# A change to a kernel

A Trainium2 kernel in raw Bass. Each change is traced through the code before it is run; then its result is given, and at the end why.

## The inputs

From the reference program:

~~~python
kernel_name = 'mk_xattn_ffn_d1_seqx_r4_7411a9'
~~~

The reference program's inputs, by name, type and shape:

~~~text
x: float32 [2, 512, 256]
ctx_1024: float32 [2, 1024, 256]
L0_xattn_cos: float32 [1024, 32]
L0_xattn_sin: float32 [1024, 32]
L0_xattn_ln_lat_g: float32 [256]
L0_xattn_ln_lat_b: float32 [256]
L0_xattn_ln_ctx_g: float32 [256]
L0_xattn_ln_ctx_b: float32 [256]
L0_xattn_Wq: float32 [256, 1024]
L0_xattn_Wkv: float32 [256, 2048]
L0_xattn_Wo: float32 [1024, 256]
L0_xattn_bo: float32 [256]
L0_ffn_wg: float32 [256, 8]
L0_ffn_W: float32 [8, 256, 256]
L0_ffn_b: float32 [8, 256]
~~~

## The kernel

This version passes the check below. Parts that the changes do not touch are left out, as marked.

~~~python
import concourse.bass as bass
from concourse import mybir
from concourse.alu_op_type import AluOpType as ALU
from contextlib import ExitStack
import math
FP32 = mybir.dt.float32
FP32R = mybir.dt.float32r
BF16 = mybir.dt.bfloat16
ACT = mybir.ActivationFunctionType
AX = mybir.AxisListType
PART = 128
BANK = 512
HEADS, DHEAD = 16, 64
EPS = 1e-5
CLIP = 11.0
SCALE = DHEAD ** -0.5
E_MIN, E_MAX = math.exp(-CLIP), math.exp(CLIP)
def xattn_moe_kernel(nc, x, ctx_1024, cos, sin, lat_g, lat_b, ctx_g, ctx_b, Wq, Wkv, Wo, bo, wg, W, b, out):
    BATCH, N, DIM = x.shape
    S = ctx_1024.shape[1]
    E = wg.shape[1]
    INNER = HEADS * DHEAD
    KT = DIM // PART
    NT = BATCH * N // PART
    NTB = N // PART
    ST = S // PART
    STA = BATCH * ST
    PAIRS = HEADS // 2
    PW = 2 * DHEAD
    PIECES = ST // 2
    CAP = BATCH * N // E
# ... lines 32 to 43 left out
    with es:
        def sb(name, shape, dt=FP32):
            return es.enter_context(nc.sbuf_tensor(name, shape, dt))
        def over(name, shape, place, dt=FP32):
            return nc.alloc_sbuf_tensor_at(name, shape, dt, offset=place)
        def sem(name):
            return es.enter_context(nc.semaphore(name))
# ... lines 51 to 58 left out
        k_stack = sb("k_stack", [PART, BATCH, 2, S], FP32R)
# ... lines 60 to 63 left out
        P_SLOTS = 4
        probs_space = -(-nc.sbuf_base // 32) * 32
        probs = sb("probs", [PART, P_SLOTS, 2, N])
        psum_acc = sb("psum_acc", [PART, BATCH, 2 * N])
        cosT = sb("cosT", [PART, ST, 2, 2, DHEAD // 2])
        sinT = sb("sinT", [PART, ST, 2, 2, DHEAD // 2])
        w_raw = sb("w_raw", [PART, KT, 3, PW])
        wkv_h = sb("wkv_h", [PART, KT, 2, PW], FP32R)
        wkv_l = sb("wkv_l", [PART, KT, 2, PW], FP32R)
        wq_h = sb("wq_h", [PART, KT, PW], FP32R)
        wq_l = sb("wq_l", [PART, KT, PW], FP32R)
        rope_a = sb("rope_a", [PART, 2, 2 * PW])
        rope_b = sb("rope_b", [PART, 2, 2 * PW])
        k_rot = sb("k_rot", [PART, 2, 2 * PW])
        k_nat = sb("k_nat", [PART, 2, 4, 2, DHEAD], FP32R)
        o_raw = sb("o_raw", [PART, BATCH, N])
        den_sb = sb("den_sb", [64, BATCH, N])
        den_t = sb("den_t", [PART, BATCH, 8])
        rden_t = sb("rden_t", [PART, BATCH, 8])
        rden_b = sb("rden_b", [PART, BATCH, N])
        attn_T = sb("attn_T", [PART, PAIRS, BATCH * N])
        wo_sb = sb("wo_sb", [PART, PAIRS, DIM])
        ident = sb("ident", [PART, PART])
        ones = sb("ones", [PART, 32])
        lng = sb("lng", [PART, 4, KT])
# ... lines 89 to 91 left out
        GR = NTB + ST
# ... lines 93 to 128 left out
        psum = es.enter_context(nc.psum_tensor("psum", [PART, 8, BANK], FP32))
        scores = [psum[:, 0:2, :], psum[:, 2:4, :]]
        PROJ = (4, 5)
        o_ps = psum[:, 6, :]
        den_ps = psum[:, 7, :]
        scratch = nc.dram_tensor("rden_scratch", [BATCH, 2 * N], FP32, kind="Internal").ap()
        x_loaded = [sem(f"x_loaded_{half}") for half in range(BATCH)]
        ctx_loaded = [sem(f"ctx_loaded_{half}") for half in range(BATCH)]
        consts_loaded = sem("consts_loaded")
        cs_loaded, tail_loaded, consts_made = sem("cs_loaded"), sem("tail_loaded"), sem("consts_made")
        dve_step = sem("dve_step")
        pool_step = sem("pool_step")
        var_ready, std_ready = sem("var_ready"), sem("std_ready")
        ctx_normed, x_normed = sem("ctx_normed"), sem("x_normed")
        rstd_ready, turned_low_last = sem("rstd_ready"), sem("turned_low_last")
        turned, turned_full, turned_high, turned_low = sem("turned"), sem("turned_full"), sem("turned_high"), sem("turned_low")
        W_turned, W_high, W_low, W_loaded = sem("W_turned"), sem("W_high"), sem("W_low"), sem("W_loaded")
        w_loaded, w_high, w_split = sem("w_loaded"), sem("w_high"), sem("w_split")
        kv_done, kt_done, q_done, q_spread = sem("kv_done"), sem("kt_done"), sem("q_done"), sem("q_spread")
        v_copied, kt_copied, q_copied, q_split = sem("v_copied"), sem("kt_copied"), sem("q_copied"), sem("q_split")
        rope_terms, k_summed, k_high, k_ready = sem("rope_terms"), sem("k_summed"), sem("k_high"), sem("k_ready")
        s_done, exp_done, clipped, summed = sem("s_done"), sem("exp_done"), sem("clipped"), sem("summed")
        av_done, o_copied, den_done, den_copied = sem("av_done"), sem("o_copied"), sem("den_done"), sem("den_copied")
        den_turned, rden_made, rden_stored = sem("den_turned"), sem("rden_made"), sem("rden_stored")
        rden_spread, heads_normed = sem("rden_spread"), sem("heads_normed")
        bias_added = sem("bias_added")
        wo_part_done, wo_part_added = sem("wo_part_done"), sem("wo_part_added")
        wo_done, x1_made, x1n_made = sem("wo_done"), sem("x1_made"), sem("x1n_made")
        x1_turned, x1T_copied, x1T_high, x1T_low = sem("x1_turned"), sem("x1T_copied"), sem("x1T_high"), sem("x1T_low")
        logits_done = sem("logits_done")
        shifted_made, expd_made, mask_made = sem("shifted_made"), sem("expd_made"), sem("mask_made")
        ranks_done, weight_made, weight_turned = sem("ranks_done"), sem("weight_made"), sem("weight_turned")
        weightT_copied, bias_done, tile_made = sem("weightT_copied"), sem("bias_done"), sem("tile_made")
        ffn_done, ffn_added, out_stored = sem("ffn_done"), sem("ffn_added"), sem("out_stored")
        UNITS = 2 * PAIRS
        last_unit = UNITS - 1
        TURNS = KT * (ST // 4 + 1)
        CTX_TURNS = KT * (ST // 4)
        assert CTX_TURNS == PIECES
        TURN_BANKS = (0, 1, 2, 3, 6, 7)
        def above_zero(value):
            return not isinstance(value, int) or value > 0
        def turn_group(half, g):
            t4, k = divmod(g, KT)
            if t4 < ST // 4:
                t0 = half * ST + 4 * t4
                cols = slice(t0 * PART, (t0 + 4) * PART)
                return ctx_n, t0, k, ctxT_h[:, k, cols], ctxT_l[:, k, cols], 2
            t0 = half * NTB
            cols = slice(t0 * PART, (t0 + 4) * PART)
            return x_n, t0, k, xT_h[:, k, cols], xT_l[:, k, cols], 0
        def kv_bank(p):
            return 0 if p == 0 else 1
        block = es.enter_context(nc.Block())
        @block.sync
        def _(sp):
            for half in range(BATCH):
                sp.dma_start(x_sb[:, half * NTB:(half + 1) * NTB, :], x_v[:, half * NTB:(half + 1) * NTB, :]).then_inc(x_loaded[half], 16)
                for h in range(2 * half, 2 * half + 2):
                    sp.dma_start(ctx_n[:, 4 * h:4 * h + 4, :], ctx_v[:, 4 * h:4 * h + 4, :]).then_inc(ctx_loaded[half], 16)
            def count(value):
                return value if isinstance(value, int) else sp.snap(sp.to_reg(value))
            sp.dma_start(w_raw[:, :, 0, :], Wq_v[:, :, 0:PW]).then_inc(w_loaded, 16)
            for c in range(2):
                sp.dma_start(w_raw[:, :, 1 + c, :], Wkv_v[:, :, c, 0:PW]).then_inc(w_loaded, 16)
            for h in range(2):
                sp.dma_start(cosT[:, :, h, 0, :], cos_v).then_inc(cs_loaded, 16)
# ... lines 196 to 201 left out
            def sum_counts(u):
                return count(u - 1), count(u + 1), count(16 * (u + 1))
            def spread_sums(counts, b_):
# ... lines 205 to 213 left out
                for h in range(2):
                    sp.dma_start(rden_b[64 * h:64 * h + 64, b_, :],
                                 scratch[b_:b_ + 1, h * N:(h + 1) * N].broadcast_to([64, N])).then_inc(rden_spread, 16)
            def spread_queries(done, bw):
                for parts, written in ((q_high, q_copied), (q_low, q_split)):
                    sp.wait_ge(written, done)
                    for h in range(2):
                        sp.dma_start(parts[(1 - h) * DHEAD:(2 - h) * DHEAD, bw, h, :].bitcast(FP32),
                                     parts[h * DHEAD:(h + 1) * DHEAD, bw, h, :].bitcast(FP32)).then_inc(q_spread, 16)
            def iteration(i, first=False):
                if not first:
                    sums_1 = sum_counts(2 * i - 1)
                queries_1 = count(4 * i + 4)
                sums_0 = sum_counts(2 * i)
                queries_0 = count(4 * i + 6)
                cols = bass.ds(count((i + 1) * PW), PW)
                sp.dma_start(w_raw[:, :, 0, :], Wq_v[:, :, cols]).then_inc(w_loaded, 16)
                for c in range(2):
                    sp.dma_start(w_raw[:, :, 1 + c, :], Wkv_v[:, :, c, cols]).then_inc(w_loaded, 16)
                spread_queries(queries_1, 1)
                if not first:
                    spread_sums(sums_1, 1)
                spread_queries(queries_0, 0)
                spread_sums(sums_0, 0)
# ... lines 238 to 251 left out
        def _(pool):
            steps = [0]
            def then(ins):
                steps[0] += 1
                ins.then_inc(pool_step, 1)
                pool.wait_ge(pool_step, steps[0])
            then(nc.gpsimd.memset(ident[:, :], 0.0))
            nc.gpsimd.affine_select(out=ident[:, :], in_=ident[:, :], compare_op=ALU.not_equal, fill=1.0, base=0,
                                    pattern=[[-1, PART]], channel_multiplier=1).then_inc(consts_made, 1)
            nc.gpsimd.memset(ones[:, :], 1.0).then_inc(consts_made, 1)
            with nc.allow_non_contiguous_dma(reason="256 values each"):
                for n, v in enumerate((lat_g, lat_b, ctx_g, ctx_b)):
                    pool.dma_start(lng[:, n, :], v.rearrange("(k p) -> p k", p=PART)).then_inc(consts_loaded, 16)
            pool.dma_start(bo_b[:, :], bo.rearrange("(o n) -> o n", o=1).broadcast_to([PART, DIM])).then_inc(consts_loaded, 16)
            one = ones[:, 0:1].unsqueeze(2).unsqueeze(3)
            def split_pair(i):
                pool.wait_ge(w_loaded, 48 * (i + 1))
                if above_zero(i):
                    pool.wait_ge(kv_done, 2 * PIECES * i)
                nc.gpsimd.tensor_tensor(wkv_h[:, :, :, :], w_raw[:, :, 1:3, :], one.broadcast_to([PART, KT, 2, PW]),
                                        ALU.mult).then_inc(w_high, 1)
                nc.gpsimd.tensor_copy(wq_h[:, :, :], w_raw[:, :, 0, :]).then_inc(w_high, 1)
                pool.wait_ge(w_high, 2 * (i + 1))
                nc.gpsimd.tensor_tensor(wkv_l[:, :, :, :], w_raw[:, :, 1:3, :], wkv_h[:, :, :, :].bitcast(FP32),
                                        ALU.subtract).then_inc(w_split, 1)
                nc.gpsimd.tensor_tensor(wq_l[:, :, :], w_raw[:, :, 0, :], wq_h[:, :, :].bitcast(FP32),
                                        ALU.subtract).then_inc(w_split, 1)
            pool.wait_ge(consts_made, 2)
            def low_keys(w, p):
                t = PIECES * w + p
                pool.wait_ge(k_high, t + 1)
                nc.gpsimd.tensor_tensor(k_nat[:, p % 2, :, 1, :], k_rot[:, p % 2, :].rearrange("p (a d) -> p a d", a=4),
                                        k_nat[:, p % 2, :, 0, :].bitcast(FP32), ALU.subtract).then_inc(k_ready, 1)
            def iteration(i):
                for p in range(PIECES):
                    low_keys(2 * i + 1, p)
                split_pair(i + 1)
                for p in range(PIECES):
                    low_keys(2 * i + 2, p)
            def low_turned(half, g):
                _, _, _, high, low, _ = turn_group(half, g)
                n = half * TURNS + g
                pool.wait_ge(turned_high, n + 1)
                nc.gpsimd.tensor_tensor(low, full[:, n % 4, :], high.bitcast(FP32), ALU.subtract).then_inc(turned_low, 1)
            split_pair(0)
            for g in range(TURNS):
                low_turned(0, g)
            nc.gpsimd.memset(ones_b[:, :], 1.0).then_inc(consts_made, 1)
            then(nc.gpsimd.memset(upper_b[:, :], 0.0))
            nc.gpsimd.affine_select(out=upper_b[:, :], in_=upper_b[:, :], compare_op=ALU.is_ge, fill=1.0, base=0,
                                    pattern=[[-1, PART]], channel_multiplier=1).then_inc(consts_made, 1)
            for e in range(E):
                last = nc.gpsimd.memset(rank_w[:, e:e + 1], float(E - e))
            last.then_inc(consts_made, 1)
            for n in range(PIECES):
                low_keys(0, n)
                low_turned(1, n)
            pool.wait_ge(x_normed, 2 * BATCH)
            pool.wait_ge(consts_loaded, 80)
            for t in range(NT):
                last = nc.gpsimd.tensor_tensor(x_sb[:, t, :], x_sb[:, t, :], bo_b[:, :], ALU.add)
            last.then_inc(bias_added, 1)
            iteration(0)
            with pool.Fori(1, PAIRS - 1) as i:
                iteration(i)
            for p in range(PIECES):
                low_keys(last_unit, p)
        @block.scalar
        def _(act):
            def inverse_roots(n, sl):
                act.wait_ge(var_ready, n)
                nc.scalar.activation(std[:, sl], var[:, sl], ACT.Sqrt).then_inc(std_ready, 1)
            def scale_turned(half, g):
                _, _, k, high, _, c = turn_group(half, g)
                n = half * TURNS + g
                act.wait_ge(turned, n + 1)
                if n >= 4:
                    act.wait_ge(turned_low, n - 3)
                nc.scalar.activation(full[:, n % 4, :], psum[:, TURN_BANKS[g], :], ACT.Identity, scale=lng[:, c, k:k + 1],
                                     bias=lng[:, c + 1, k:k + 1]).then_inc(turned_full, 1)
                act.wait_ge(turned_full, n + 1)
                nc.scalar.copy(high, full[:, n % 4, :]).then_inc(turned_high, 1)
            def high_W(g):
                ep, k = divmod(g, KT)
                act.wait_ge(W_turned, g + 1)
                nc.scalar.copy(WT_h[:, k, 2 * ep:2 * ep + 2, :],
                               psum[:, g % 4, :].rearrange("p (e f) -> p e f", e=2)).then_inc(W_high, 1)
            def copy_v(w, bw, p):
                act.wait_ge(kv_done, PIECES * w + p + 1)
                nc.scalar.copy(v_sb[:, bw, 2 * p:2 * p + 2, :],
                               psum[:, PROJ[kv_bank(p)], 2 * PW:4 * PW].rearrange("p (t n) -> p t n", t=2)).then_inc(v_copied, 1)
            def high_keys(w, p):
                t = PIECES * w + p
                act.wait_ge(k_summed, t + 1)
                if above_zero(t - 1):
                    act.wait_ge(kt_done, t - 1)
                nc.scalar.copy(k_nat[:, p % 2, :, 0, :], k_rot[:, p % 2, :].rearrange("p (a d) -> p a d", a=4)).then_inc(k_high, 1)
            def copy_kt(w, bw, p):
                act.wait_ge(kt_done, PIECES * w + p + 1)
                nc.scalar.copy(k_stack[:, bw, :, 2 * p * PART:(2 * p + 2) * PART],
                               psum[:, PROJ[0], :].rearrange("p (h s) -> p h s", h=2)).then_inc(kt_copied, 1)
            def copy_q(w, bw):
                act.wait_ge(q_done, w + 1)
                for h in range(2):
                    rows = slice(h * DHEAD, (h + 1) * DHEAD)
                    nc.scalar.copy(q_high[rows, bw, h, :], psum[rows, PROJ[1], :]).then_inc(q_copied, 1)
            def copy_o(u, b_):
                act.wait_ge(av_done, ST * (u + 1))
                if above_zero(u - 1):
                    act.wait_ge(heads_normed, u - 1)
                nc.scalar.copy(o_raw[:, b_, :], o_ps).then_inc(o_copied, 1)
            def copy_den(u, b_):
                act.wait_ge(den_done, u + 1)
                if above_zero(u - 1):
                    act.wait_ge(den_turned, 32 * (u - 1))
                nc.scalar.copy(den_sb[:, b_, :], den_ps[0:64, :]).then_inc(den_copied, 1)
            def unit(u, b_, before=True, after=True):
                w, bw = u + 1, 1 - b_
                for j in range(ST):
                    c = ST * u + j
                    act.wait_ge(s_done, c + 1)
                    if above_zero(c - P_SLOTS + 1):
                        act.wait_ge(av_done, c - P_SLOTS + 1)
                        jp = (j - P_SLOTS) % ST
                        act.wait_ge(summed, (ST - 1) * (u if j >= P_SLOTS else u - 1) + max(jp, 1))
                    nc.scalar.activation(probs[:, j % P_SLOTS, :, :], scores[j % 2], ACT.Exp, scale=SCALE).then_inc(exp_done, 1)
                    if before and j == 1:
                        copy_o(u - 1, bw)
                    if before and j == 2:
                        copy_den(u - 1, bw)
                    if after:
                        if j == 0:
                            copy_q(w, bw)
                        if 1 <= j < 1 + PIECES:
                            high_keys(w, j - 1)
                        if j < PIECES:
                            copy_v(w, bw, j)
                        if 2 <= j < 2 + PIECES:
                            copy_kt(w, bw, j - 2)
            inverse_roots(1, slice(0, GR))
            inverse_roots(2, slice(0, NTB))
            act.wait_ge(consts_loaded, 80)
            for g in range(TURNS):
                scale_turned(0, g)
            inverse_roots(3, slice(0, GR))
            copy_q(0, 0)
            copy_v(0, 0, 0)
            copy_v(0, 0, 1)
            high_keys(0, 0)
            scale_turned(1, 0)
            copy_kt(0, 0, 0)
            high_keys(0, 1)
            copy_v(0, 0, 2)
            scale_turned(1, 1)
            inverse_roots(4, slice(0, NTB))
            copy_kt(0, 0, 1)
            high_keys(0, 2)
            copy_v(0, 0, 3)
            scale_turned(1, 2)
            high_keys(0, 3)
            scale_turned(1, 3)
            copy_kt(0, 0, 2)
            copy_kt(0, 0, 3)
            for g in range(CTX_TURNS, TURNS):
                scale_turned(1, g)
            unit(0, 0, before=False)
            unit(1, 1)
            with act.Fori(1, PAIRS - 1) as i:
                unit(2 * i, 0)
                unit(2 * i + 1, 1)
            unit(last_unit - 1, 0)
            unit(last_unit, 1, after=False)
            copy_o(last_unit, 1)
            copy_den(last_unit, 1)
            def roots_x1(g):
                inverse_roots(5 + g, slice(g * NTB, (g + 1) * NTB))
            def copy_x1T(g):
                cols = slice(g * N, (g + 1) * N)
                for k in range(KT):
                    act.wait_ge(x1_turned, KT * g + k + 1)
                    nc.scalar.copy(x_1T[:, k, cols], psum[:, 4 + 2 * g + k, :]).then_inc(x1T_copied, 1)
                for k in range(KT):
                    act.wait_ge(x1T_copied, KT * g + k + 1)
                    nc.scalar.copy(x_1Th[:, k, cols], x_1T[:, k, cols]).then_inc(x1T_high, 1)
            def exp_logits(g):
                ts = slice(g * NTB, (g + 1) * NTB)
                act.wait_ge(shifted_made, g + 1)
                nc.scalar.activation(expd[:, ts, :], shifted[:, ts, :], ACT.Exp).then_inc(expd_made, 1)
            def copy_weightT(g):
                act.wait_ge(weight_turned, g + 1)
                nc.scalar.copy(weight_T[:, g * N:(g + 1) * N], psum[0:E, 4 + 2 * g, :]).then_inc(weightT_copied, 1)
            for g in range(E // 2):
                high_W(g)
# ... lines 445 to 455 left out
        def _(dve):
            steps = [0]
            def then(ins):
                steps[0] += 1
                ins.then_inc(dve_step, 1)
                dve.wait_ge(dve_step, steps[0])
            def inverse_std(sl, ready):
                dve.wait_ge(std_ready, ready)
                then(nc.vector.reciprocal(rs_a[:, sl], std[:, sl]))
                then(nc.vector.tensor_tensor(rs_b[:, sl], rs_a[:, sl], rs_a[:, sl], ALU.mult))
                then(nc.vector.tensor_tensor(rs_b[:, sl], rs_b[:, sl], var[:, sl], ALU.mult))
                then(nc.vector.tensor_scalar(rs_b[:, sl], rs_b[:, sl], -0.5, 1.5, ALU.mult, ALU.add))
                nc.vector.tensor_tensor(rstd[:, sl], rs_a[:, sl], rs_b[:, sl], ALU.mult).then_inc(rstd_ready, 1)
                dve.wait_ge(rstd_ready, ready)
            def stats(tiles, at):
                for t in range(tiles.shape[1]):
                    last = nc.vector.bn_stats(bn[:, at + t, :], tiles[:, t, :])
                then(last)
                for t in range(tiles.shape[1]):
                    last = nc.vector.bn_aggr(mv[:, at + t, :], bn[:, at + t, :])
                then(last)
            def add_eps(sl):
                nc.vector.tensor_scalar(var[:, sl], mv[:, sl, 1], EPS, None, ALU.add).then_inc(var_ready, 1)
            def normalise(dst, src, t, at):
                return nc.vector.tensor_scalar(dst[:, t, :], src[:, t, :], mv[:, at + t, 0:1], rstd[:, at + t:at + t + 1],
                                               ALU.subtract, ALU.mult)
            def x_stats(half):
                dve.wait_ge(x_loaded[half], 16)
                stats(x_sb[:, half * NTB:(half + 1) * NTB, :], 0)
            def ctx_stats(half):
                dve.wait_ge(ctx_loaded[half], 32)
                stats(ctx_n[:, half * ST:(half + 1) * ST, :], NTB)
                add_eps(slice(0, GR))
            def normalise_rows(half):
                x0, c0 = half * NTB, half * ST
                inverse_std(slice(0, GR), 2 * half + 1)
                for t in range(NTB):
                    last = normalise(x_n, x_sb, x0 + t, -x0)
                then(last)
                for t in range(ST):
                    normalise(ctx_n, ctx_n, c0 + t, NTB - c0).then_inc(ctx_normed, 1)
            def stats_again(half):
                x0 = half * NTB
                stats(x_n[:, x0:x0 + NTB, :], 0)
                add_eps(slice(0, NTB))
            def normalise_x_again(half):
                x0 = half * NTB
                inverse_std(slice(0, NTB), 2 * half + 2)
                for t in range(NTB):
                    last = normalise(x_n, x_n, x0 + t, -x0)
                last.then_inc(x_normed, 2)
            def low_turned(half, g):
                _, _, _, high, low, _ = turn_group(half, g)
                n = half * TURNS + g
                dve.wait_ge(turned_high, n + 1)
                nc.vector.tensor_tensor(low, full[:, n % 4, :], high.bitcast(FP32), ALU.subtract).then_inc(turned_low_last, 1)
            def rope(w, p):
                t = PIECES * w + p
                src = psum[:, PROJ[kv_bank(p)], 0:2 * PW].rearrange("p (a f c) -> p a f c", f=2, c=DHEAD // 2)
                cosv = cosT[:, 2 * p:2 * p + 2, :, :, :].rearrange("p t h f c -> p (t h) f c")
                sinv = sinT[:, 2 * p:2 * p + 2, :, :, :].rearrange("p t h f c -> p (t h) f c")
                a, bb, kr = rope_a[:, p % 2, :], rope_b[:, p % 2, :], k_rot[:, p % 2, :]
                a4 = a.rearrange("p (a f c) -> p a f c", f=2, c=DHEAD // 2)
                b4 = bb.rearrange("p (a f c) -> p a f c", f=2, c=DHEAD // 2)
                dve.wait_ge(v_copied, t + 1)
                nc.vector.tensor_tensor(a4, src, cosv, ALU.mult).then_inc(rope_terms, 1)
                nc.vector.tensor_tensor(b4, src[:, :, ::-1, :], sinv, ALU.mult).then_inc(rope_terms, 1)
                dve.wait_ge(rope_terms, 2 * (t + 1))
                if above_zero(t - 1):
                    dve.wait_ge(k_ready, t - 1)
                nc.vector.tensor_tensor(kr, a, bb, ALU.add).then_inc(k_summed, 1)
            def split_q(w, bw):
                dve.wait_ge(q_copied, 2 * (w + 1))
                for h in range(2):
                    rows = slice(h * DHEAD, (h + 1) * DHEAD)
                    nc.vector.tensor_tensor(q_low[rows, bw, h, :], psum[rows, PROJ[1], :], q_high[rows, bw, h, :].bitcast(FP32),
                                            ALU.subtract).then_inc(q_split, 1)
            def invert_sums(u, b_):
                dve.wait_ge(den_turned, 32 * (u + 1))
                if above_zero(u - 1):
                    dve.wait_ge(rden_stored, 16 * (u - 1))
                nc.vector.reciprocal(rden_t[:, b_, :], den_t[:, b_, :]).then_inc(rden_made, 1)
            def norm_heads(i, u, b_):
                dve.wait_ge(rden_spread, 32 * (u + 1))
                dve.wait_ge(o_copied, u + 1)
                dst = attn_T[:, bass.ds(i, 1), b_ * N:(b_ + 1) * N].rearrange("p o n -> p (o n)")
                nc.vector.tensor_tensor(dst, o_raw[:, b_, :], rden_b[:, b_, :], ALU.mult).then_inc(heads_normed, 1)
            def add_part(t):
                dve.wait_ge(wo_part_done, t - t % 2 + 2)
                nc.vector.tensor_tensor(x_sb[:, t, :], psum[:, 4 + t // 2, (t % 2) * DIM:(t % 2 + 1) * DIM],
                                        x_sb[:, t, :], ALU.add).then_inc(wo_part_added, 1)
            def unit(i, u, b_, before=1, after=True):
                w, bw = u + 1, 1 - b_
                for j in range(ST):
                    c = ST * u + j
                    chunk = probs[:, j % P_SLOTS, :, :].rearrange("p h n -> p (h n)")
                    dve.wait_ge(exp_done, c + 1)
                    nc.vector.tensor_scalar(chunk, chunk, E_MIN, E_MAX, ALU.max, ALU.min).then_inc(clipped, 1)
                    if j >= 1:
                        dve.wait_ge(clipped, c + 1)
                        if j == 1 and before >= 2:
                            dve.wait_ge(den_done, u - 1)
                        if j >= 2:
                            dve.wait_ge(summed, (ST - 1) * u + j - 1)
                        prev = probs[:, 0, :, :].rearrange("p h n -> p (h n)") if j == 1 else psum_acc[:, b_, :]
                        nc.vector.tensor_tensor(psum_acc[:, b_, :], prev, chunk, ALU.add).then_inc(summed, 1)
                    if j == 1 and before >= 2:
                        norm_heads(i - 1, u - 2, b_)
                    if not after and 5 <= j < 7:
                        add_part(j - 5)
                    if after and j == 0:
                        split_q(w, bw)
                    if after and j < PIECES:
                        rope(w, j)
                    if j == 4 and before >= 1:
                        invert_sums(u - 1, bw)
# ... lines 572 to 600 left out
            def slices(g):
                return slice(g * NTB, (g + 1) * NTB), range(g * NTB, (g + 1) * NTB)
            def x1_stats(g):
                ts, tiles = slices(g)
                for t in tiles:
                    dve.wait_ge(wo_done, t - t % 2 + 2)
                    nc.vector.tensor_tensor(x_1[:, t, :], psum[:, 4 + t // 2, (t % 2) * DIM:(t % 2 + 1) * DIM],
                                            x_sb[:, t, :], ALU.add).then_inc(x1_made, 1)
                dve.wait_ge(x1_made, (g + 1) * NTB)
                stats(x_1[:, ts, :], g * NTB)
                add_eps(ts)
            def x1_normalise(g):
                ts, tiles = slices(g)
                inverse_std(ts, 5 + g)
                for t in tiles:
                    normalise(x_1n, x_1, t, 0).then_inc(x1n_made, 1)
            def low_W(g):
                ep, k = divmod(g, KT)
                dve.wait_ge(W_high, g + 1)
                nc.vector.tensor_tensor(WT_l[:, k, 2 * ep:2 * ep + 2, :], psum[:, g % 4, :].rearrange("p (e f) -> p e f", e=2),
                                        WT_h[:, k, 2 * ep:2 * ep + 2, :].bitcast(FP32), ALU.subtract).then_inc(W_low, 1)
            def low_x1T(g):
                cols = slice(g * N, (g + 1) * N)
                for k in range(KT):
                    dve.wait_ge(x1T_high, KT * g + k + 1)
                    nc.vector.tensor_tensor(x_1Tl[:, k, cols], x_1T[:, k, cols], x_1Th[:, k, cols].bitcast(FP32),
                                            ALU.subtract).then_inc(x1T_low, 1)
            def choose(g):
                ts, _ = slices(g)
# ... lines 630 to 632 left out
                nc.vector.tensor_tensor(shifted[:, ts, :], logit[:, ts, :], lmax[:, ts].unsqueeze(2).broadcast_to([PART, NTB, E]),
                                        ALU.subtract).then_inc(shifted_made, 1)
                dve.wait_ge(shifted_made, g + 1)
                dve.wait_ge(consts_made, 5)
# ... lines 637 to 646 left out
            def weigh_tokens(g):
                ts, _ = slices(g)
                dve.wait_ge(ranks_done, g + 1)
                then(nc.vector.scalar_tensor_tensor(out=weight[:, ts, :],
                                                    in0=psum[:, 5 + 2 * g, 0:NTB * E].rearrange("p (t e) -> p t e", e=E),
                                                    scalar=float(CAP), in1=mask[:, ts, :], op0=ALU.is_lt, op1=ALU.mult))
                nc.vector.tensor_tensor(weight[:, ts, :], weight[:, ts, :], gate[:, ts].unsqueeze(2).broadcast_to([PART, NTB, E]),
                                        ALU.mult).then_inc(weight_made, 1)
                dve.wait_ge(weight_made, g + 1)
# ... lines 656 to 671 left out
            def add_bias(t):
                dve.wait_ge(bias_done, t - t % 2 + 2)
                nc.vector.tensor_tensor(acc[:, t, :], psum[:, 4 + t // 2, (t % 2) * DIM:(t % 2 + 1) * DIM],
                                        acc[:, t, :], ALU.add).then_inc(tile_made, 1)
            dve.wait_ge(bias_added, 1)
            x1_stats(0)
            invert_sums(last_unit, 1)
# ... lines 679 to 708 left out
        def _(pe):
            def turn_rows(half, g):
                src, t0, k, _, _, _ = turn_group(half, g)
                if src is ctx_n:
                    pe.wait_ge(ctx_normed, t0 + 4)
                else:
                    pe.wait_ge(x_normed, 2 * (half + 1))
                if half:
                    pe.wait_ge(turned_full, g + 1)
                for n in range(4):
                    last = nc.tensor.transpose(psum[:, TURN_BANKS[g], n * PART:(n + 1) * PART],
                                               src[:, t0 + n, k * PART:(k + 1) * PART], ident[:, :])
                last.then_inc(turned, 1)
            def project_kv(w, bw, p):
                if p == 0:
                    if above_zero(PIECES * w):
                        pe.wait_ge(kt_copied, PIECES * w)
                elif p == 1:
                    pe.wait_ge(q_split, 2 * (w + 1))
                else:
                    pe.wait_ge(rope_terms, 2 * (PIECES * w + p))
                bank = psum[:, PROJ[kv_bank(p)], :].rearrange("p (c t n) -> p c t n", c=2, t=2)
                for t in range(2):
                    cols = slice((bw * ST + 2 * p + t) * PART, (bw * ST + 2 * p + t + 1) * PART)
                    terms = [(a, w_) for k in range(KT) for a, w_ in
                             ((ctxT_h[:, k, cols], wkv_h[:, k, :, :]), (ctxT_h[:, k, cols], wkv_l[:, k, :, :]),
                              (ctxT_l[:, k, cols], wkv_h[:, k, :, :]))]
                    for n, (a, w_) in enumerate(terms):
                        last = nc.tensor.matmul(bank[:, :, t, :], a, w_, start=(n == 0), stop=(n == len(terms) - 1))
                last.then_inc(kv_done, 1)
            def turn_keys(w, p):
                pe.wait_ge(k_ready, PIECES * w + p + 1)
                if p > 0:
                    pe.wait_ge(kt_copied, PIECES * w + p)
                for h in range(2):
                    for t in range(2):
                        last = nc.tensor.transpose(psum[:, PROJ[0], (2 * h + t) * PART:(2 * h + t + 1) * PART],
                                                   k_nat[:, p % 2, 2 * t + h, :, :].rearrange("p a d -> p (a d)").bitcast(FP32),
                                                   ident[:, :])
                last.then_inc(kt_done, 1)
            def project_q(i, w, bw):
                pe.wait_ge(w_split, 2 * (i + 1))
                if above_zero(w):
                    pe.wait_ge(rope_terms, 2 * PIECES * w)
                cols = slice(bw * N, (bw + 1) * N)
                terms = [(w_, a) for k in range(KT) for w_, a in
                         ((wq_h[:, k, :], xT_h[:, k, cols]), (wq_h[:, k, :], xT_l[:, k, cols]),
                          (wq_l[:, k, :], xT_h[:, k, cols]))]
                for n, (w_, a) in enumerate(terms):
                    last = nc.tensor.matmul(psum[:, PROJ[1], :], w_, a, start=(n == 0), stop=(n == len(terms) - 1))
                last.then_inc(q_done, 1)
            def score(u, b_, j):
                c = ST * u + j
                if j == 0:
                    pe.wait_ge(kt_copied, PIECES * (u + 1))
                    pe.wait_ge(q_split, 2 * (u + 1))
                    pe.wait_ge(q_spread, 64 * (u + 1))
                if above_zero(c - 1):
                    pe.wait_ge(exp_done, c - 1)
                for h in range(2):
                    keys = k_stack[:, b_, h, j * PART:(j + 1) * PART]
                    nc.tensor.matmul(scores[j % 2][:, h, :], keys, q_high[:, b_, h, :], start=True, stop=False)
                    last = nc.tensor.matmul(scores[j % 2][:, h, :], keys, q_low[:, b_, h, :], start=False, stop=True)
                last.then_inc(s_done, 1)
            def weigh_values(u, b_, j):
                if j == 0:
                    pe.wait_ge(v_copied, PIECES * (u + 1))
                    if above_zero(u):
                        pe.wait_ge(o_copied, u)
                pe.wait_ge(clipped, ST * u + j + 1)
                for h in range(2):
                    last = nc.tensor.matmul(o_ps[64 * h:64 * h + 64, :], v_sb[:, b_, j, h * DHEAD:(h + 1) * DHEAD],
                                            probs[:, j % P_SLOTS, h, :], start=(j == 0), stop=(j == ST - 1))
                last.then_inc(av_done, 1)
            def sum_probs(u, b_):
                pe.wait_ge(summed, (ST - 1) * (u + 1))
                if above_zero(u):
                    pe.wait_ge(den_copied, u)
                for h in range(2):
                    last = nc.tensor.matmul(den_ps[32 * h:32 * h + 32, :], ones[:, :], psum_acc[:, b_, h * N:(h + 1) * N],
                                            start=True, stop=True)
                last.then_inc(den_done, 1)
            def turn_W(g):
                ep, k = divmod(g, KT)
                if g == 0:
                    pe.wait_ge(exp_done, ST * UNITS)
                    pe.wait_ge(W_loaded, 16)
                if g >= 4:
# ... lines 797 to 801 left out
            def out_half(t):
                return psum[:, 4 + t // 2, (t % 2) * DIM:(t % 2 + 1) * DIM]
            def wo_part(t, pairs=range(PAIRS - 1)):
                for r in pairs:
                    last = nc.tensor.matmul(out_half(t), attn_T[:, r, t * PART:(t + 1) * PART], wo_sb[:, r, :],
                                            start=(r == 0), stop=(r == PAIRS - 2))
                if r == PAIRS - 2:
                    last.then_inc(wo_part_done, 1)
            def wo_last(g):
                pe.wait_ge(heads_normed, last_unit + g)
                pe.wait_ge(wo_part_added, (g + 1) * NTB)
                for t in range(g * NTB, (g + 1) * NTB):
                    nc.tensor.matmul(out_half(t), attn_T[:, PAIRS - 1, t * PART:(t + 1) * PART], wo_sb[:, PAIRS - 1, :],
                                     start=True, stop=True).then_inc(wo_done, 1)
            def unit(i, u, b_, before=True, after=True):
                w, bw, iw = u + 1, 1 - b_, i + b_
                if not after:
                    pe.wait_ge(tail_loaded, 48)
                    pe.wait_ge(heads_normed, last_unit - 2)
                    pe.wait_ge(kt_copied, PIECES * UNITS)
                    pe.wait_ge(rope_terms, 2 * PIECES * UNITS)
                for j in range(ST):
                    if j < ST - 1:
                        score(u, b_, j + 1)
                    elif after:
                        score(w, bw, 0)
                    if before and j == 1:
                        sum_probs(u - 1, bw)
                    if after:
                        if 2 <= j < 2 + PIECES:
                            turn_keys(w, j - 2)
                        if j == 0:
                            project_q(iw, w, bw)
                        if j < PIECES:
                            project_kv(w, bw, j)
                    elif j % 2:
                        wo_part(j // 2, range(PAIRS // 2, PAIRS - 1))
                    else:
                        wo_part(j // 2, range(PAIRS // 2))
                    if j >= 1:
                        weigh_values(u, b_, j - 1)
                    elif before:
                        weigh_values(u - 1, bw, ST - 1)
            pe.wait_ge(consts_made, 2)
            for g in range(TURNS):
                turn_rows(0, g)
            pe.wait_ge(turned_low, TURNS)
            project_q(0, 0, 0)
            project_kv(0, 0, 0)
            project_kv(0, 0, 1)
            for p in range(2, PIECES):
                turn_rows(1, p - 2)
                turn_keys(0, p - 2)
                project_kv(0, 0, p)
            for p in range(2, PIECES):
                turn_rows(1, p)
                turn_keys(0, p)
            for g in range(CTX_TURNS, TURNS):
                turn_rows(1, g)
            pe.wait_ge(turned_full, 2 * TURNS)
            score(0, 0, 0)
            pe.wait_ge(turned_low, TURNS + CTX_TURNS)
            pe.wait_ge(turned_low_last, TURNS - CTX_TURNS)
            unit(0, 0, 0, before=False)
            unit(0, 1, 1)
# ... lines 867 to 873 left out
            def turn_x1(g):
                for k in range(KT):
                    for n in range(NTB):
                        t = g * NTB + n
                        pe.wait_ge(x1n_made, t + 1)
                        last = nc.tensor.transpose(psum[:, 4 + 2 * g + k, n * PART:(n + 1) * PART],
                                                   x_1n[:, t, k * PART:(k + 1) * PART], ident[:, :])
                    last.then_inc(x1_turned, 1)
            def gate_logits(g):
                pe.wait_ge(x1T_copied, KT * (g + 1))
                for n in range(NTB):
                    t = g * NTB + n
                    for k in range(KT):
                        last = nc.tensor.matmul(psum[:, 4 + 2 * g, n * E:(n + 1) * E], x_1T[:, k, t * PART:(t + 1) * PART],
                                                wg_sb[:, k, :], start=(k == 0), stop=(k == KT - 1))
                last.then_inc(logits_done, 1)
# ... lines 890 to 915 left out
            def turn_weights(g):
                pe.wait_ge(weight_made, g + 1)
                for n in range(NTB):
                    last = nc.tensor.transpose(psum[0:E, 4 + 2 * g, n * PART:(n + 1) * PART], weight[:, g * NTB + n, :],
                                               ident[:, :])
                last.then_inc(weight_turned, 1)
            def experts_bias(g):
                pe.wait_ge(weightT_copied, g + 1)
                for t in range(g * NTB, (g + 1) * NTB):
                    nc.tensor.matmul(out_half(t), weight_T[:, t * PART:(t + 1) * PART], b_sb[:, :],
                                     start=True, stop=True).then_inc(bias_done, 1)
            wo_last(0)
            for g in range(E // 2):
                turn_W(g)
            pe.wait_ge(o_copied, UNITS)
            pe.wait_ge(den_copied, UNITS)
            wo_part(NTB)
            wo_part(NTB + 1)
# ... lines 934 to 955 left out
_INS = ['x', 'ctx_1024', 'L0_xattn_cos', 'L0_xattn_sin', 'L0_xattn_ln_lat_g', 'L0_xattn_ln_lat_b', 'L0_xattn_ln_ctx_g',
        'L0_xattn_ln_ctx_b', 'L0_xattn_Wq', 'L0_xattn_Wkv', 'L0_xattn_Wo', 'L0_xattn_bo', 'L0_ffn_wg', 'L0_ffn_W', 'L0_ffn_b']
_OUTS = [((2, 512, 256), 'float32')]
def kernel(**inputs):
# ... lines 960 to 965 left out
    for name in _INS:
        a = _np.ascontiguousarray(inputs[name])
        arrays[f"in_{name}_dram"] = a
        args.append(nc.dram_tensor(f"in_{name}_dram", a.shape, _mybir.dt.from_np(a.dtype), kind="ExternalInput").ap())
    for i, (shape, dtype) in enumerate(_OUTS):
        dt = _mybir.dt.from_np(_np.dtype(dtype))
        args.append(nc.dram_tensor(f"out_{i}_dram", shape, dt, kind="ExternalOutput").ap())
# ... lines 973 to 976 left out
~~~

## The check

Each version is built for the chip and then run in the instruction-level simulator with its race detector on. The run must end, and the outputs must be finite and agree with the reference within bounds. A version can fail by a data race, a semaphore race, a deadlock, NaN or inf, wrong values, a read of memory that it has not written, or a refusal by the build. The simulator fills memory that was never written with NaN and refuses most reads of bytes that still belong to an earlier tile.

## Change 1, to the kernel above

~~~diff
--- before.py
+++ after.py
@@ -75,7 +75,7 @@
         rope_a = sb("rope_a", [PART, 2, 2 * PW])
         rope_b = sb("rope_b", [PART, 2, 2 * PW])
         k_rot = sb("k_rot", [PART, 2, 2 * PW])
-        k_nat = sb("k_nat", [PART, 2, 4, 2, DHEAD], FP32R)
+        kt_full = sb("kt_full", [PART, 2, BANK])
         o_raw = sb("o_raw", [PART, BATCH, N])
         den_sb = sb("den_sb", [64, BATCH, N])
         den_t = sb("den_t", [PART, BATCH, 8])
@@ -146,7 +146,7 @@
         w_loaded, w_high, w_split = sem("w_loaded"), sem("w_high"), sem("w_split")
         kv_done, kt_done, q_done, q_spread = sem("kv_done"), sem("kt_done"), sem("q_done"), sem("q_spread")
         v_copied, kt_copied, q_copied, q_split = sem("v_copied"), sem("kt_copied"), sem("q_copied"), sem("q_split")
-        rope_terms, k_summed, k_high, k_ready = sem("rope_terms"), sem("k_summed"), sem("k_high"), sem("k_ready")
+        rope_terms, k_summed, k_high, k_low = sem("rope_terms"), sem("k_summed"), sem("k_high"), sem("k_low")
         s_done, exp_done, clipped, summed = sem("s_done"), sem("exp_done"), sem("clipped"), sem("summed")
         av_done, o_copied, den_done, den_copied = sem("av_done"), sem("o_copied"), sem("den_done"), sem("den_copied")
         den_turned, rden_made, rden_stored = sem("den_turned"), sem("rden_made"), sem("rden_stored")
@@ -177,6 +177,8 @@
             t0 = half * NTB
             cols = slice(t0 * PART, (t0 + 4) * PART)
             return x_n, t0, k, xT_h[:, k, cols], xT_l[:, k, cols], 0
+        def head_rows(h):
+            return slice(h * DHEAD, (h + 1) * DHEAD)
         def kv_bank(p):
             return 0 if p == 0 else 1
         block = es.enter_context(nc.Block())
@@ -277,17 +279,20 @@
                 nc.gpsimd.tensor_tensor(wq_l[:, :, :], w_raw[:, :, 0, :], wq_h[:, :, :].bitcast(FP32),
                                         ALU.subtract).then_inc(w_split, 1)
             pool.wait_ge(consts_made, 2)
-            def low_keys(w, p):
-                t = PIECES * w + p
-                pool.wait_ge(k_high, t + 1)
-                nc.gpsimd.tensor_tensor(k_nat[:, p % 2, :, 1, :], k_rot[:, p % 2, :].rearrange("p (a d) -> p a d", a=4),
-                                        k_nat[:, p % 2, :, 0, :].bitcast(FP32), ALU.subtract).then_inc(k_ready, 1)
+            def low_keys(w, bw, half):
+                pool.wait_ge(k_high, 4 * w + 2 * half + 2)
+                cols = slice(half * BANK, (half + 1) * BANK)
+                for h in range(2):
+                    nc.gpsimd.tensor_tensor(k_stack[head_rows(1 - h), bw, h, cols], kt_full[head_rows(h), half, :],
+                                            k_stack[head_rows(h), bw, h, cols].bitcast(FP32), ALU.subtract).then_inc(k_low, 1)
+                    pool.wait_ge(k_low, 4 * w + 2 * half + h + 1)
             def iteration(i):
-                for p in range(PIECES):
-                    low_keys(2 * i + 1, p)
+                for half in range(2):
+                    low_keys(2 * i + 1, 1, half)
                 split_pair(i + 1)
-                for p in range(PIECES):
-                    low_keys(2 * i + 2, p)
+                pool.wait_ge(w_split, 2 * (i + 2))
+                for half in range(2):
+                    low_keys(2 * i + 2, 0, half)
             def low_turned(half, g):
                 _, _, _, high, low, _ = turn_group(half, g)
                 n = half * TURNS + g
@@ -303,19 +308,22 @@
             for e in range(E):
                 last = nc.gpsimd.memset(rank_w[:, e:e + 1], float(E - e))
             last.then_inc(consts_made, 1)
-            for n in range(PIECES):
-                low_keys(0, n)
-                low_turned(1, n)
+            for half in range(2):
+                low_turned(1, 2 * half)
+                low_turned(1, 2 * half + 1)
+                pool.wait_ge(turned_low, TURNS + 2 * half + 2)
+                low_keys(0, 0, half)
             pool.wait_ge(x_normed, 2 * BATCH)
             pool.wait_ge(consts_loaded, 80)
             for t in range(NT):
                 last = nc.gpsimd.tensor_tensor(x_sb[:, t, :], x_sb[:, t, :], bo_b[:, :], ALU.add)
             last.then_inc(bias_added, 1)
+            pool.wait_ge(bias_added, 1)
             iteration(0)
             with pool.Fori(1, PAIRS - 1) as i:
                 iteration(i)
-            for p in range(PIECES):
-                low_keys(last_unit, p)
+            for half in range(2):
+                low_keys(last_unit, 1, half)
         @block.scalar
         def _(act):
             def inverse_roots(n, sl):
@@ -340,20 +348,19 @@
                 act.wait_ge(kv_done, PIECES * w + p + 1)
                 nc.scalar.copy(v_sb[:, bw, 2 * p:2 * p + 2, :],
                                psum[:, PROJ[kv_bank(p)], 2 * PW:4 * PW].rearrange("p (t n) -> p t n", t=2)).then_inc(v_copied, 1)
-            def high_keys(w, p):
-                t = PIECES * w + p
-                act.wait_ge(k_summed, t + 1)
-                if above_zero(t - 1):
-                    act.wait_ge(kt_done, t - 1)
-                nc.scalar.copy(k_nat[:, p % 2, :, 0, :], k_rot[:, p % 2, :].rearrange("p (a d) -> p a d", a=4)).then_inc(k_high, 1)
-            def copy_kt(w, bw, p):
-                act.wait_ge(kt_done, PIECES * w + p + 1)
-                nc.scalar.copy(k_stack[:, bw, :, 2 * p * PART:(2 * p + 2) * PART],
-                               psum[:, PROJ[0], :].rearrange("p (h s) -> p h s", h=2)).then_inc(kt_copied, 1)
+            def copy_kt(w, bw, half):
+                act.wait_ge(kt_done, PIECES * w + 2 * half + 2)
+                if above_zero(w):
+                    act.wait_ge(k_low, 4 * w + 2 * half - 2)
+                nc.scalar.copy(kt_full[:, half, :], psum[:, PROJ[0], :]).then_inc(kt_copied, 1)
+                act.wait_ge(kt_copied, 2 * w + half + 1)
+                for h in range(2):
+                    nc.scalar.copy(k_stack[head_rows(h), bw, h, half * BANK:(half + 1) * BANK],
+                                   kt_full[head_rows(h), half, :]).then_inc(k_high, 1)
             def copy_q(w, bw):
                 act.wait_ge(q_done, w + 1)
                 for h in range(2):
-                    rows = slice(h * DHEAD, (h + 1) * DHEAD)
+                    rows = head_rows(h)
                     nc.scalar.copy(q_high[rows, bw, h, :], psum[rows, PROJ[1], :]).then_inc(q_copied, 1)
             def copy_o(u, b_):
                 act.wait_ge(av_done, ST * (u + 1))
@@ -382,12 +389,10 @@
                     if after:
                         if j == 0:
                             copy_q(w, bw)
-                        if 1 <= j < 1 + PIECES:
-                            high_keys(w, j - 1)
                         if j < PIECES:
                             copy_v(w, bw, j)
-                        if 2 <= j < 2 + PIECES:
-                            copy_kt(w, bw, j - 2)
+                        if j in (3, 5):
+                            copy_kt(w, bw, (j - 3) // 2)
             inverse_roots(1, slice(0, GR))
             inverse_roots(2, slice(0, NTB))
             act.wait_ge(consts_loaded, 80)
@@ -397,21 +402,15 @@
             copy_q(0, 0)
             copy_v(0, 0, 0)
             copy_v(0, 0, 1)
-            high_keys(0, 0)
             scale_turned(1, 0)
-            copy_kt(0, 0, 0)
-            high_keys(0, 1)
             copy_v(0, 0, 2)
             scale_turned(1, 1)
             inverse_roots(4, slice(0, NTB))
-            copy_kt(0, 0, 1)
-            high_keys(0, 2)
+            copy_kt(0, 0, 0)
             copy_v(0, 0, 3)
             scale_turned(1, 2)
-            high_keys(0, 3)
             scale_turned(1, 3)
-            copy_kt(0, 0, 2)
-            copy_kt(0, 0, 3)
+            copy_kt(0, 0, 1)
             for g in range(CTX_TURNS, TURNS):
                 scale_turned(1, g)
             unit(0, 0, before=False)
@@ -522,12 +521,12 @@
                 nc.vector.tensor_tensor(b4, src[:, :, ::-1, :], sinv, ALU.mult).then_inc(rope_terms, 1)
                 dve.wait_ge(rope_terms, 2 * (t + 1))
                 if above_zero(t - 1):
-                    dve.wait_ge(k_ready, t - 1)
+                    dve.wait_ge(kt_done, t - 1)
                 nc.vector.tensor_tensor(kr, a, bb, ALU.add).then_inc(k_summed, 1)
             def split_q(w, bw):
                 dve.wait_ge(q_copied, 2 * (w + 1))
                 for h in range(2):
-                    rows = slice(h * DHEAD, (h + 1) * DHEAD)
+                    rows = head_rows(h)
                     nc.vector.tensor_tensor(q_low[rows, bw, h, :], psum[rows, PROJ[1], :], q_high[rows, bw, h, :].bitcast(FP32),
                                             ALU.subtract).then_inc(q_split, 1)
             def invert_sums(u, b_):
@@ -721,8 +720,8 @@
                 last.then_inc(turned, 1)
             def project_kv(w, bw, p):
                 if p == 0:
-                    if above_zero(PIECES * w):
-                        pe.wait_ge(kt_copied, PIECES * w)
+                    if above_zero(w):
+                        pe.wait_ge(kt_copied, 2 * w)
                 elif p == 1:
                     pe.wait_ge(q_split, 2 * (w + 1))
                 else:
@@ -737,14 +736,12 @@
                         last = nc.tensor.matmul(bank[:, :, t, :], a, w_, start=(n == 0), stop=(n == len(terms) - 1))
                 last.then_inc(kv_done, 1)
             def turn_keys(w, p):
-                pe.wait_ge(k_ready, PIECES * w + p + 1)
-                if p > 0:
-                    pe.wait_ge(kt_copied, PIECES * w + p)
-                for h in range(2):
-                    for t in range(2):
-                        last = nc.tensor.transpose(psum[:, PROJ[0], (2 * h + t) * PART:(2 * h + t + 1) * PART],
-                                                   k_nat[:, p % 2, 2 * t + h, :, :].rearrange("p a d -> p (a d)").bitcast(FP32),
-                                                   ident[:, :])
+                pe.wait_ge(k_summed, PIECES * w + p + 1)
+                if p == 2:
+                    pe.wait_ge(kt_copied, 2 * w + 1)
+                for t in range(2):
+                    cols = slice((2 * (p % 2) + t) * PART, (2 * (p % 2) + t + 1) * PART)
+                    last = nc.tensor.transpose(psum[:, PROJ[0], cols], k_rot[:, p % 2, t * PW:(t + 1) * PW], ident[:, :])
                 last.then_inc(kt_done, 1)
             def project_q(i, w, bw):
                 pe.wait_ge(w_split, 2 * (i + 1))
@@ -760,9 +757,11 @@
             def score(u, b_, j):
                 c = ST * u + j
                 if j == 0:
-                    pe.wait_ge(kt_copied, PIECES * (u + 1))
+                    pe.wait_ge(k_low, 4 * u + 2)
                     pe.wait_ge(q_split, 2 * (u + 1))
                     pe.wait_ge(q_spread, 64 * (u + 1))
+                if j == ST // 2:
+                    pe.wait_ge(k_low, 4 * u + 4)
                 if above_zero(c - 1):
                     pe.wait_ge(exp_done, c - 1)
                 for h in range(2):
@@ -818,7 +817,7 @@
                 if not after:
                     pe.wait_ge(tail_loaded, 48)
                     pe.wait_ge(heads_normed, last_unit - 2)
-                    pe.wait_ge(kt_copied, PIECES * UNITS)
+                    pe.wait_ge(kt_copied, 2 * UNITS)
                     pe.wait_ge(rope_terms, 2 * PIECES * UNITS)
                 for j in range(ST):
                     if j < ST - 1:
@@ -828,8 +827,6 @@
                     if before and j == 1:
                         sum_probs(u - 1, bw)
                     if after:
-                        if 2 <= j < 2 + PIECES:
-                            turn_keys(w, j - 2)
                         if j == 0:
                             project_q(iw, w, bw)
                         if j < PIECES:
@@ -842,6 +839,8 @@
                         weigh_values(u, b_, j - 1)
                     elif before:
                         weigh_values(u - 1, bw, ST - 1)
+                    if after and 1 <= j < 1 + PIECES:
+                        turn_keys(w, j - 1)
             pe.wait_ge(consts_made, 2)
             for g in range(TURNS):
                 turn_rows(0, g)
~~~

### Trace

1. Hunks in order.
 - `k_nat` (fp32r) is replaced by `kt_full` [128, 2, 512] fp32.
 - Semaphore `k_ready` becomes `k_low`, and the helper `head_rows` is added.
 - Pool `low_keys` now works per half, from `kt_full` and `k_stack` into `k_stack`. Waits on `w_split`, `turned_low`, `bias_added` and `k_low` are added.
 - ACT `high_keys` is removed. `copy_kt` works per half, and the set-up and unit order change.
 - DVE `rope` waits on `kt_done`.
 - PE `project_kv`, `turn_keys`, `score` and the tail wait get new counts, and `turn_keys` moves to the end of a j trip.

2. Space. `k_nat` took 2·4·2·64·4 = 4096 B per partition, and `kt_full` takes 2·512·4 = 4096 B in the same place, so later addresses do not move. The `over` placements are left out; whether a late overlay lies on `kt_full` cannot be read, and no guess is made.

3. Layout. S = 1024, ST = 8, PIECES = 4, KT = 2. `rope` lays `k_rot` out as (t h) then d, so `k_rot[:, p % 2, t * PW:(t + 1) * PW]` transposes to rows h·64+d. Columns `(2 * (p % 2) + t) * PART` put pieces 0 and 1 in 0..511, which is half 0 in key order. Pieces 2 and 3 give half 1. This matches `half * BANK` in `k_stack`.

4. Do high and low rows still meet the right queries? Head 1 now has its high part on rows 64..127 and its low part on rows 0..63, where the old kernel had high on rows 0..63 for both heads. `spread_queries` copies rows of head h to the other 64 rows for both `q_high` and `q_low`, so each half holds the same query. The contraction gives (high + low)·q either way. Both `k_stack` producers write an fp32r tensor, and the subtraction reads the rounded high value. The values agree.

5. Operand rules. Pool reads SBUF only. The two inputs share start partition 0 or 64 and the output starts at the other. The Trainium skill gives each Pool core 16 partitions and warns that consecutive Pool instructions are no barrier between cores. It does not say that an output on other partitions is refused. For the hazard, each shifted instruction is followed by `pool.wait_ge(k_low, 4 * w + 2 * half + h + 1)`. Earlier Pool work is closed by the `turned_low`, `bias_added` and `w_split` waits. ACT copies keep input and output on the same rows. The transposes take fp32 `k_rot` and `ident` into fp32 PSUM.

6. Counts. Per w: `kt_done` 4, `kt_copied` 2, `k_high` 4, `k_low` 4.
 - w=0 half 0: `copy_kt` waits `kt_done` 2, raises `kt_copied` to 1, waits 1, raises `k_high` to 2. Pool waits 2 and raises `k_low` to 2. `score(0, 0, 0)` waits 2.
 - Half 1: `kt_done` 4, `k_high` 4, `k_low` 4. `score` at j=4 waits 4.
 - Middle w=7: `k_low` starts at 28, Pool waits 29 to 32; score j=0 waits 30, j=4 waits 32.
 - Last w=15: `k_low` reaches 64 and score j=4 waits 64; `kt_copied` reaches 32 = `2 * UNITS`.
 Each semaphore has one incrementing engine.

7. Is `kt_full` overwritten too early? Slot `half` was last read by `low_keys(w-1, half)`, which ends at 4(w-1)+2half+2 = 4w+2half-2. That is exactly the wait in `copy_kt`, and `k_low` follows the ACT reads through `k_high`. The high copies wait on `kt_copied` after the first copy, so ACT does not read a pending write.

8. Is `k_stack` overwritten while scores read it? In unit u, buffer `bw` belonged to unit u-1. Its last score preceded the last exp of unit u-1, which ACT waited for through `s_done`. ACT writes later, and Pool writes after `k_high`. Pool's buffers are 1 for 2i+1 and last_unit and 0 for 2i+2, as on ACT. That closes the reuse.

9. Bank 4. `project_kv(w, bw, 0)` writes it, and ACT `copy_v` and DVE `rope` read it. `turn_keys(w, 0)` waits `k_summed` 4w+1, which follows `rope_terms` and `v_copied` of that piece. Pieces 1 to 3 of the projection use bank 5. Piece 2's transposes wait `kt_copied` 2w+1, after ACT has emptied half 0; the next `project_kv` p=0 waits `2 * w`. For the last unit, `wo_part` in bank 4 follows `kt_copied` 32. No two engines meet there.

10. `k_rot` reuse: `rope` t waits `kt_done` t-1, so transpose t-2 is done. PE is now the only reader.

11. Set-up order, tested for a cycle. PE runs rows(1,0), keys 0, kv 2, rows(1,1), keys 1, kv 3, rows(1,2), keys 2, rows(1,3), keys 3. ACT's `copy_kt(0, 0, 0)` needs keys 1, which need only `rope` 1. Then `copy_v` 3 needs kv 3, which needs `rope` 2 and so `kt_done` 1. Keys 2 need `kt_copied` 1, given before. Keys 3 need `rope` 3, which follows `copy_v` 3.
 Pool does low turns 0 and 1 (`turned_low` 8), keys half 0, turns 2 and 3 (10), keys half 1. `scale_turned(1, 5)` needs 8. Part of DVE's set-up order is left out, yet `copy_v` 2 and 3 already sat behind keys 0 and 1 on PE, so the new `kt_done` waits add no later event.

12. Steady unit. PE j=3 issues score 4, kv 3, weigh 2, then keys 2, which wait for ACT at j=3. ACT at j=3 needs score 3 (PE j=2), kv 3 (issued before keys 2) and keys 1 (PE j=2). Keys 3 at PE j=4 need `rope` 3, fed by ACT `copy_v` 3 ahead of `copy_kt` in the same trip. ACT j=5 needs score 5 and keys 3, both in PE j=4.
 `copy_kt` also waits `k_low` 4u+2 and 4u+4, from keys made in the previous unit. Could `split_pair(i+1)` hold those back? It needs `kv_done` 8(i+1), reached at j=3 of unit 2i, and the next pair's weights, loaded on an unchanged path. No cycle appears.

13. Names. `high_keys` and `k_nat` have no printed use left, and `head_rows` is defined before the engine blocks.

14. Weighing. The riskiest new access is Pool's cross-partition write to `k_stack`, closed for the reader by `pe.wait_ge(k_low, 4 * u + 2)` and the j=4 wait, and for reuse by step 8. The remaining doubt is unprinted overlays on `kt_full` and the builder's view of the shifted Pool operand. Nothing printed fails, so the forecast is a pass.

Verdict before the run: it passes the check (chance of passing: 80 in 100).

### Result

The version passed the check.

## Why change 1 passed

A near version failed with a data race:

~~~text
RaceCondition: Serialization hazard (Pool instruction with Q7 core 4 writing SBUF partitions 64-79 then Pool instruction with Q7 core 0 writing SBUF partitions 64-79): the earlier instruction is Pool instruction #36 and engine Pool is only synchronized with Pool instructions through #25 when the current instruction issues; two Q7 cores both reading, or both writing, the same 16 SBUF partitions at the same time can corrupt data and hang the Pool engine (seen on trn2 hardware). Make the Pool engine wait for the earlier instruction's completion before it issues the current one.
Earlier instruction:
[cut]
~~~

From that version to this one:

~~~diff
--- before.py
+++ after.py
@@ -286,8 +286,10 @@
                     nc.gpsimd.tensor_tensor(k_stack[head_rows(1 - h), bw, h, cols], kt_full[head_rows(h), half, :],
                                             k_stack[head_rows(h), bw, h, cols].bitcast(FP32), ALU.subtract).then_inc(k_low, 1)
+                    pool.wait_ge(k_low, 4 * w + 2 * half + h + 1)
             def iteration(i):
                 for half in range(2):
                     low_keys(2 * i + 1, 1, half)
                 split_pair(i + 1)
+                pool.wait_ge(w_split, 2 * (i + 2))
                 for half in range(2):
                     low_keys(2 * i + 2, 0, half)
@@ -310,4 +312,5 @@
                 low_turned(1, 2 * half)
                 low_turned(1, 2 * half + 1)
+                pool.wait_ge(turned_low, TURNS + 2 * half + 2)
                 low_keys(0, 0, half)
             pool.wait_ge(x_normed, 2 * BATCH)
@@ -316,4 +319,5 @@
                 last = nc.gpsimd.tensor_tensor(x_sb[:, t, :], x_sb[:, t, :], bo_b[:, :], ALU.add)
             last.then_inc(bias_added, 1)
+            pool.wait_ge(bias_added, 1)
             iteration(0)
             with pool.Fori(1, PAIRS - 1) as i:
~~~

The riskiest place is Pool's shifted write in `low_keys`. With h=0, `k_stack[head_rows(1 - h), bw, h, cols]` starts at partition 64, so Q7 core 0 writes 64-79. In the full-width Pool instructions around it, core 4 writes those partitions. The message states the rule: two cores must not both write, or both read, the same 16 partitions at once, so Pool must wait for the earlier instruction. The GPSIMD page agrees that consecutive Pool instructions are no barrier between cores.

The near version lacked four waits. Its message names core 4, then core 0, on 64-79, with #36 not known complete. The first is full-width and the second is an h=0 subtraction. The pair is likely `low_turned(1, 1)` followed by `low_keys(0, 0, 0)`, because that is the first change of width; the message does not name the lines. `pool.wait_ge(turned_low, TURNS + 2 * half + 2)`, 8 then 10, closes it. `pool.wait_ge(bias_added, 1)` and `pool.wait_ge(w_split, 2 * (i + 2))` do the same before later keys. The `k_low` wait covers the return to full width. Removing each wait singly was not run.

The older kernel's `low_keys` covered all partitions from 0, so each core kept its own 16.

On a chip. No chip run of this version is shown, and a pass in the simulator leaves that open.

The trace in hindsight. The forecast was right. Step 5 decided it: it named the cross-core hazard and the `k_low`, `turned_low`, `bias_added` and `w_split` waits that close it.

Step 11 is false where it says kv 3 needs "`rope` 2 and so `kt_done` 1". kv 3 waits `rope_terms` 6, and `rope` 2 issues its two terms before its `kt_done` wait; only its final add needs `kt_done` 1. The conclusion of no cycle stands.

The pass settles, for the check, the doubts about overlays in step 2 and about the shifted Pool operand in steps 5 and 14. Step 2 rested on left-out lines, and step 11 partly on DVE's left-out set-up order.

To carry over. When a Pool instruction's operand moves to another start partition, recount which Q7 core touches each 16 partitions, and check for a completion wait against the neighbouring Pool instructions on both sides.
